# A change to a kernel

A Trainium2 kernel in raw Bass. Each change is traced through the code before it is run; then its result is given, and at the end why.

## The inputs

From the reference program:

~~~python
kernel_name = 'mk_decoder_preln_d1_seqx_r8_9a05ab'
~~~

The reference program's inputs, by name, type and shape:

~~~text
x: float32 [4, 256, 256]
ctx_512: float32 [4, 256, 64]
L0_attn_Wq: float32 [256, 1024]
L0_attn_Wk: float32 [256, 2048]
L0_attn_Wv: float32 [256, 2048]
L0_attn_Wb: float32 [256, 16]
L0_attn_Wa: float32 [256, 8]
L0_attn_A_log: float32 [8]
L0_attn_dt_bias: float32 [8]
L0_attn_conv_q_w: float32 [1024, 1, 4]
L0_attn_conv_k_w: float32 [2048, 1, 4]
L0_attn_conv_v_w: float32 [2048, 1, 4]
L0_attn_Wg: float32 [256, 1024]
L0_attn_norm_w: float32 [128]
L0_attn_Wo: float32 [1024, 256]
L0_xattn_Wq: float32 [64, 64]
L0_xattn_Wk: float32 [64, 64]
L0_xattn_gamma_raw: float32 []
L0_ffn_gate_w: float32 [8, 256]
L0_ffn_base_gate_up: float32 [256, 1408]
L0_ffn_base_down: float32 [704, 256]
L0_ffn_expert_gate_up: float32 [8, 256, 1408]
L0_ffn_expert_down: float32 [8, 704, 256]
~~~

## The kernel

This version passes the check below. Parts that the changes do not touch are left out, as marked.

~~~python
from contextlib import ExitStack
import numpy as np
import concourse.bass as bass
from concourse import mybir
F32 = mybir.dt.float32
ALU = mybir.AluOpType
ACT = mybir.ActivationFunctionType
P = 128
BATCH, SEQ, HID = 4, 256, 256
T = BATCH * SEQ
KT_H = HID // P
TT_N = T // P
HEADS, DH = 8, 128
STEPS = 64
CH = SEQ // STEPS
MU = 2 * STEPS
BC = BATCH * CH
NB = 32
BLOCKS = MU // NB
HALF = NB // 2
CONV = 4
EPS = 1e-5
CTX = 64
TOPK = int(SEQ * 0.3)
ROUNDS = -(-TOPK // 8)
LN_EXP = "natural_log_exp_and_others"
# ... lines 27 to 30 left out
def mask_table():
# ... lines 32 to 40 left out
    tt = np.arange(STEPS)[None, :]
    out["upto"] = ht <= tt
    out["seen"] = t // 2 <= tt
# ... lines 44 to 50 left out
    out["tiles"] = np.broadcast_to(np.arange(SLOT_TILES), (P, SLOT_TILES))
# ... lines 52 to 54 left out
MASK_AT = {}
# ... lines 56 to 60 left out
def some(v):
    return not isinstance(v, int) or v > 0
class Head:
    def __init__(self, h, par, use):
        self.h, self.par, self.use = h, par, use
# ... lines 66 to 73 left out
FIRST, BLOCKS_64, LAST = "first", "blocks of 64", "last"
# ... lines 75 to 77 left out
        3: {"B": [("vtok", 2)]},
        4: {"E": [("out", 1)], "B": [("gate", 0)]},
        5: {"B": [("vtok", 3)]},
        6: {"B": [("kend", 0)]},
        7: {"E": [("out", 2)]},
        8: {"B": [("kend", 1)]},
        9: {"B": [("kend", 2), ("gate", 1)]},
        10: {"B": [("p32", 0), ("p32", 1)], "E": [("out", 3)]},
        11: {"B": [("t32", 0), ("t32", 1)]},
        BLOCKS_64: {"B": [("x32", 0), ("x32", 1)]},
        LAST: {"B": [("p64", 0), ("p64", 1), ("t64", 0), ("t64", 1)]}}
PLACES = [FIRST] + list(range(12)) + [BLOCKS_64, LAST]
# ... lines 90 to 96 stand in the diff
    return [] if step < 2 else [step - 2] if step < HEADS else [HEADS - 2, HEADS - 1] if step == HEADS else []
def order_table():
    out = {}
    for step in range(HEADS + 3):
        for place in PLACES:
            for stage, items in items_at(place):
                if 0 <= step - LAG[stage] < HEADS:
                    for kind, n in items:
                        out[kind, step - LAG[stage], n] = len(out)
    return out
ORDER = order_table()
AT_ORDER = list(ORDER)
# ... lines 109 to 111 left out
def attention(nc, ctx, t, dram):
    sb, sem = t["sb"], t["sem"]
    masks, gam, gwT = t["masks"], t["gam"], t["gwT"]
    def mask(name, first=0, rows=P):
        at, n = MASK_AT[name]
        return masks[first:first + rows, at:at + n]
    ident, ones = mask("ident"), mask("ones")
    eps, one = (mask("scal")[:, i:i + 1] for i in (3, 4))
# ... lines 120 to 137 left out
    cwh = [sb(f"cwh{i}", [P, 5, CONV]) for i in range(2)]
# ... lines 139 to 161 left out
    kraw, qraw = kq[:, :, 0:MU], kq[:, :, MU:MU + STEPS]
    dx = sb("dx", [P, BC, STEPS])
    ex = sb("ex", [P, BC, STEPS])
    dm = sb("dm", [P, BC, STEPS])
    y = [sb(f"y{i}", [P, 2, SEQ]) for i in range(2)]
    g_sums = sb("g_sums", [P, 4, HEADS, BC])
    g_cols, g_rows = g_sums[:, 0, :, :], g_sums[:, 1, :, :].rearrange("p h n -> p (h n)")
    aT = sb("aT", [P, BATCH, CH, MU])
    TT = [sb(f"TT{i}", [P, BATCH, CH, MU]) for i in range(2)]
    X1 = sb("X1", [P, BC, NB])
    P32 = sb("P32", [P, BC, NB])
    XP = sb("XP", [P, BC, STEPS])
    blk = sb("blk", [P, NB, NB])
    inv = sb("inv", [P, HALF, NB])
    term = sb("term", [P, 136])
    a_blocks = nc.dram_tensor("a_blocks", (BC * BLOCKS * NB * NB,), F32, kind="Internal").ap()
    sums = nc.dram_tensor("sums", (HEADS * BC * STEPS,), F32, kind="Internal").ap()
    inverses = nc.dram_tensor("inverses", (BC * BLOCKS * NB * NB,), F32, kind="Internal").ap()
    bankA, bankB, bankN, bankC = t["banks"][0:2], t["banks"][2:5], t["banks"][5], t["banks"][6:8]
    zs = vraw[:, 0:BC // 2 * 24].rearrange("p (n c) -> p n c", c=24)
    zt = vraw[:, 512:512 + 384].rearrange("p (i n) -> p i n", i=3)
    flat = [w[:, :, :, :].rearrange("p b c n -> p (b c n)") for w in (kT[1], vtok[1], TT[1])]
    hT, kcT = flat[0][0:CTX, 0:T], flat[0][0:CTX, T:2 * T]
    qcT, ctok = flat[1][0:CTX, 0:T], flat[1][:, T:T + 512]
    wqk, wqkT = flat[1][0:CTX, T + 512:T + 640], flat[1][0:CTX, T + 640:T + 768]
    simout = flat[2]
    simw = [sb(f"simw{i}", [P, SEQ]) for i in range(2)]
    m8 = sb("m8", [P, 8])
    dr = sb("dr", [P, BC, STEPS])
    thr = t["thr"]
    zero = oT[:, 0, :]
    zero_done, slots_zeroed = sem("zero_done"), sem("slots_zeroed")
    t["slots_zeroed"] = slots_zeroed
# ... lines 195 to 236 left out
    conv_step = sem("conv_step")
# ... lines 238 to 254 left out
    osums_done = sem("osums_done")
    osums_turned = sem("osums_turned")
    factor_done = sem("factor_done")
    qe_done = sem("qe_done")
    b_mm = sem("b_mm")
    at_done = sem("at_done")
    qk_used = sem("qk_used")
    kend_done = sem("kend_done")
    vtok_done = sem("vtok_done")
    p32_done = sem("p32_done")
    t32_done = sem("t32_done")
    x32_done = sem("x32_done")
# ... lines 267 to 273 stand in the diff
    inv_out = sem("inv_out")
    x1_done = sem("x1_done")
    tt_in = sem("tt_in")
    tt_odd = sem("tt_odd")
    ks_mm = sem("ks_mm")
    r_done = sem("r_done")
    u_mm = sem("u_mm")
    u_done = sem("u_done")
    o_mm = sem("o_mm")
    o_done = sem("o_done")
    s_mm = sem("s_mm")
    s_done = sem("s_done")
    osq_done = sem("osq_done")
    oss_mm = sem("oss_mm")
    kt_copied = sem("kt_copied")
# ... lines 289 to 296 left out
    def raise_once(eng, who):
        for n in raised[who]:
            eng.sem_inc(n, 1)
    left = {"pair": qk_used, "kend": kend_done, "vtok": vtok_done, "p32": p32_done, "t32": t32_done, "x32": x32_done,
            "p64": p64_done, "t64": tt_done, "out": acc_done, "gate": gate_done}
    def bank_free(pe, kind, h, n):
        at = ORDER[kind, h, n] - B_BANKS
        if at >= 0:
            was, wh, wn = AT_ORDER[at]
            pe.wait_ge(left[was], PER_HEAD[was] * wh + wn + 1 + (1 if was == "out" else 0))
    def item_done(eng, kind, h, n):
        eng.wait_ge(b_mm, ORDER[kind, h, n] + 1)
# ... lines 309 to 314 stand in the diff
            sp.dma_start(acc[:, 2 * i:2 * i + 2, :], x_rows[:, 2 * i:2 * i + 2, :]).then_inc(x_in[i], 16)
        sp.dma_start(wab[:, :, 0:16], dram["Wb"].rearrange("(k p) n -> p k n", p=P)).then_inc(small_in, 16)
        sp.dma_start(wab[:, :, 16:24], dram["Wa"].rearrange("(k p) n -> p k n", p=P)).then_inc(small_in, 16)
        sp.dma_start(rows[:, 0, :], dram["A_log"].rearrange("(a n) -> a n", a=1).to_broadcast([P, HEADS])).then_inc(small_in, 16)
        sp.dma_start(rows[:, 1, :], dram["dt_bias"].rearrange("(a n) -> a n", a=1).to_broadcast([P, HEADS])).then_inc(small_in, 16)
        for i, (w, j) in enumerate((("cq", 0), ("ck", 0), ("ck", 1), ("cv", 0), ("cv", 1))):
            src = dram[w].rearrange("(j h p) a k -> j p h (a k)", p=P, h=HEADS)[j]
            sp.dma_start(cw[:, :, i, :], src).then_inc(small_in, 16)
        sp.dma_start(normw[:, :], dram["norm_w"].rearrange("(p a) -> p a", a=1)).then_inc(small_in, 16)
        sp.dma_start(ctok.rearrange("p (n d) -> p n d", d=CTX),
                     dram["ctx"].rearrange("b s d -> (b s) d").rearrange("(n p) d -> p n d", p=P)).then_inc(ctx_in, 16)
# ... lines 326 to 335 left out
        def tile_in(n):
            if n >= 2:
                sp.wait_ge(topk_step, 2 * ROUNDS * (n - 1))
            sp.dma_start(simw[n % 2][:, :], dram["sim"][n]).then_inc(sim_in[n % 2], 16)
        def tiles_out():
            for i in range(4):
                sp.wait_ge(ctx_used, 8 + i)
                sp.dma_start(dram["sim"][2 * i:2 * i + 2].rearrange("n p m -> p n m"),
                             simout[:, i * 512:(i + 1) * 512].rearrange("p (n m) -> p n m", n=2)).then_inc(sim_out, 16)
            sp.wait_ge(sim_out, 64)
        sp.wait_ge(zero_done, 1)
        for m in range(SLOT_TILES):
# ... lines 348 to 366 stand in the diff
                src = halves[i][A_h * BC // 2:(A_h + 1) * BC // 2, :].rearrange("(a n) t -> a (n t)", a=1)
                sp.dma_start(out[:, i * BC // 2:(i + 1) * BC // 2, :].rearrange("p n t -> p (n t)"),
                             src.to_broadcast([P, BC // 2 * STEPS])).then_inc(done, 16)
        def difference_rows(h):
            if h:
                sp.wait_ge(dm_done, h)
            rows_to(h, dr, dr_in)
        def decay_rows(h):
            if h:
                sp.wait_ge(qe_done, 2 * h)
            rows_to(h, ex, ex_in)
        def scatter(B):
            sp.wait_ge(inv_done, B.h + 1)
            for k in range(2):
                sp.dma_start(solved[k], inv[k * STEPS:(k + 1) * STEPS, :, :]).then_inc(inv_out, 16)
            sp.wait_ge(inv_out, 32 * (B.h + 1))
            sp.wait_ge(tt_zero, B.h + 1)
            for q in (0, 2, 1, 3):
                rows_ = slice(q * NB, (q + 1) * NB)
                sp.dma_start(TT[B.par][rows_, :, :, rows_].rearrange("p b c n -> p (b c) n"),
                             back[q]).then_inc(tt_odd if q % 2 else tt_in, 16)
        def step(A, B, C, E):
            s = number(A, B, C, E)
            if B:
                gather(B)
            if s == 1:
                decay_rows(1)
            if A and A.h < HEADS - 1:
                loads(A.h + 1)
            if 2 <= s <= HEADS:
                tile_in(s - 1)
            if s == HEADS:
                sp.wait_ge(at_done, 8 * HEADS)
                sp.wait_ge(qk_used, 8 * HEADS)
                sp.wait_ge(qe_done, 2 * HEADS)
# ... lines 402 to 404 left out
                sp.dma_start(t["simb"], dram["sim"].rearrange("n p m -> p n m")).then_inc(simb_in, 16)
# ... lines 406 to 431 left out
    def context_products(pe, first, end):
# ... lines 433 to 435 left out
        for i in range(first, end):
            bank = bankC[i % 2]
            if some(i - 1):
# ... lines 439 to 456 left out
    def context_copies(act, first, end):
        dst = [hT[:, 0:512], hT[:, 512:T], wqkT, qcT[:, 0:512], qcT[:, 512:T], kcT[:, 0:512], kcT[:, 512:T]] \
            + [simout[:, i * 512:(i + 1) * 512] for i in range(4)]
        for i, d in list(enumerate(dst))[first:end]:
            act.wait_ge(ctx_mm, i + 1)
            rows_, cols = d.shape[0], d.shape[1]
            nc.scalar.activation(d, bankC[i % 2][0:rows_, 0:cols], ACT.Copy).then_inc(ctx_used, 1)
    def tensor_program(pe):
# ... lines 465 to 482 left out
        def scalar_products():
            pe.wait_ge(g_done, 1)
            gf = g_sb[:, :, :].rearrange("p h n -> p (h n)")
            for i in range(2):
                half_ = slice(i * STEPS, (i + 1) * STEPS)
# ... lines 488 to 490 left out
            for k in range(4):
                for i in range(2):
                    half_ = slice(i * STEPS, (i + 1) * STEPS)
# ... lines 494 to 501 left out
        def proj(A, p):
# ... lines 503 to 507 left out
            if 30 * A.h + 3 * p > 3:
                pe.wait_ge(conv_step, 30 * A.h + 3 * p - 3)
# ... lines 510 to 519 left out
        def norm(A, i):
# ... lines 521 to 529 left out
            at = i % 4 * P
            for q in range(4):
                last = mm(bankN[32 * q:32 * q + 32, at:at + P], ones[:, 0:32],
                          sq[i % 2].rearrange("p (c t) -> p c t", t=P)[:, :, 32 * q:32 * q + 32], start=True, stop=True)
            last.then_inc(norm_mm, 1)
        def item(kind, n, X):
# ... lines 536 to 543 left out
            if kind in ("pair", "vtok", "kend"):
# ... lines 545 to 547 left out
                if kind == "kend":
                    pe.wait_ge(kt_copied, 4 * h + 4)
                for c in range(2 if kind == "pair" else CH):
                    out = bank[:, c * P:(c + 1) * P]
                    if kind == "pair":
                        last = mm(bank[:, c * (MU + STEPS):(c + 1) * (MU + STEPS)], kraw[:, 2 * n + c, :], kq[:, 2 * n + c, :], start=True, stop=True)
                    elif kind == "kend":
                        last = nc.tensor.transpose(out, kT[par][:, c, n, :], ident)
                    else:
                        at = (b * CH + c) * MU
                        last = nc.tensor.transpose(out, vraw[:, at:at + MU], ident)
                last.then_inc(b_mm, 1)
# ... lines 560 to 566 stand in the diff
                pe.wait_ge(p32_done, 2 * h + n + 1)
            elif kind == "x32":
                pe.wait_ge(t32_done, 2 * h + n + 1)
            elif kind == "p64":
                pe.wait_ge(x32_done, 2 * h + n + 1)
            else:
                pe.wait_ge(p64_done, 2 * h + n + 1)
            for k in range(BC // 2):
                m = n * (BC // 2) + k
                a_m, t_m = aT[:, m // CH, m % CH, :], TT[par][:, m // CH, m % CH, :]
                cols = slice(k * STEPS, (k + 1) * STEPS)
                if kind == "p32":
                    for g in range(2):
                        src, out = slice(2 * g * NB, (2 * g + 1) * NB), slice((2 * g + 1) * NB, (2 * g + 2) * NB)
                        last = mm(bank[out, k * NB:(k + 1) * NB], a_m[src, out], X1[src, m, :], start=True, stop=True)
                elif kind == "t32":
                    for g in range(2):
                        src, out = slice((2 * g + 1) * NB, (2 * g + 2) * NB), slice(2 * g * NB, (2 * g + 1) * NB)
                        last = mm(bank[out, k * NB:(k + 1) * NB], P32[src, m, :], t_m[src, src], start=True, stop=True)
# ... lines 586 to 592 left out
        def scan(C, slot):
            c, ph = slot // 3, slot % 3
            h, par = C.h, C.par
            if ph == 0 and c > 0:
                for b in range(BATCH):
                    if some(12 * h + 4 * c):
# ... lines 599 to 601 left out
            if ph == 1:
                if some(4 * h + c):
# ... lines 604 to 609 left out
                for b in range(BATCH):
                    if c > 0:
                        pe.wait_ge(r_done, 12 * h + 4 * (c - 1) + b + 1)
                    last = mm(bankC[1][:, b * P:(b + 1) * P], TT[par][:, b, c, :], R[:, b, :] if c else vtok[par][:, b, c, :],
# ... lines 614 to 642 left out
        def mix_turn(n):
            pe.wait_ge(am_done, 2 * (n // 2) + 2)
            if n < 2:
                pe.wait_ge(conv_step, 30 * HEADS)
            else:
                pe.wait_ge(mix_done, n - 1)
            for k in range(2):
                last = nc.tensor.transpose(bankA[n % 2][:, k * P:(k + 1) * P], t["am"][:, n // 2 * 2 + k, (n % 2) * P:(n % 2 + 1) * P], ident)
# ... lines 651 to 693 left out
    def scalar_program(act):
# ... lines 695 to 699 left out
        nc.scalar.preload_act_table_set(LN_EXP)
# ... lines 701 to 720 left out
        def scalar_values():
# ... lines 722 to 725 left out
            for i in range(2):
                v = bankC[i][:, 0:256].rearrange("p (i h n) -> p i h n", i=4, h=HEADS)
                ns = slice(i * BC // 2, (i + 1) * BC // 2)
# ... lines 729 to 731 left out
        def evac(A, p):
            act.wait_ge(proj_done, K_PROJ * A.h + p + 1)
            if some(10 * A.h + p - 1):
# ... lines 735 to 738 left out
            a(y[p % 2][:, :, :].rearrange("p b t -> p (b t)"), bankA[p % 2][:, :], ACT.Copy,
              scale=cwh[A.par][:, cb, 3:4]).then_inc(evac_done, 1)
        def silu(A, p):
            act.wait_ge(conv_step, 30 * A.h + 3 * p + 3)
            half = p % 2
            if p == 0 and some(A.h):
# ... lines 745 to 747 left out
            if p == 4 and some(A.h):
# ... lines 749 to 752 left out
            src, chunks, j = y[half][:, :, :].rearrange("p b t -> p (b t)"), slice(half * 8, half * 8 + 8), (0, 1, 0, 0, 1)[p // 2]
            if p // 2 == 2:
                out = qraw[:, chunks, :]
            elif p // 2 < 2:
                out = kraw[:, chunks, :].rearrange("p m (t j) -> p m t j", j=2)[:, :, :, j]
            else:
                out = dst[:, :].rearrange("p (t j) -> p t j", j=2)[:, half * 512:(half + 1) * 512, j]
            if p // 2 <= 2:
                src = src.rearrange("p (m t) -> p m t", t=STEPS)
            a(out, src, ACT.Silu).then_inc(silu_done, 1)
        def gates(B, i, bank):
            if B.h >= 2:
# ... lines 765 to 773 stand in the diff
                act.wait_ge(qk_used, 8 * A.h)
            a(dm[:, :, :], dr[:, :, :], ACT.Exp).then_inc(dm_done, 1)
        def square(A, i):
            if i >= 2:
                act.wait_ge(norm_mm, 6 * A.h + i - 1)
            if i == 0 and (not isinstance(A.h, int) or A.h >= 2):
                act.wait_ge(oss_mm, A.h - 1)
            act.wait_ge(silu_done, 10 * A.h + (4 if i < 4 else 6))
            src = kraw[:, 4 * i:4 * i + 4, :] if i < 4 else qraw[:, (i - 4) * 8:(i - 3) * 8, :]
            a(sq[i % 2].rearrange("p (m c) -> p m c", m=4 if i < 4 else 8), src, ACT.Square).then_inc(sq_done, 1)
        def out_square(C, head):
            act.wait_ge(o_done, 4 * C.h + 4)
# ... lines 786 to 788 left out
        def sigmoids():
            act.wait_ge(simb_in, 16)
            act.wait_ge(at_done, 8 * HEADS)
# ... lines 792 to 795 left out
            a(t["am"], t["simb"], ACT.Sigmoid, scale=1.0 / 16).then_inc(sig_done, 1)
            act.wait_ge(gam_done, 3)
            act.wait_ge(sig_done, 1)
            a(t["am"], t["am"], ACT.Copy, scale=gam[:, 2:3]).then_inc(sig_done, 1)
        def keep_k(B):
            for b in range(BATCH):
                if b == 0:
                    act.wait_ge(silu_done, 10 * B.h + 4)
                if b == 0 and (not isinstance(B.h, int) or B.h >= 2):
# ... lines 805 to 807 left out
        def item(kind, n, B):
# ... lines 809 to 812 left out
            if kind == "kend":
# ... lines 814 to 817 left out
                for b in range(BATCH):
                    at = b * CH + n
                    last = a(kend[:, b, n, :], bank[:, b * P:(b + 1) * P], ACT.Copy, scale=sh[B.par][:, 1, at:at + 1])
# ... lines 821 to 835 left out
            ms = slice(n * (BC // 2), (n + 1) * (BC // 2))
            full = bank[:, :].rearrange("p (m c) -> p m c", c=STEPS)
            tiles32 = bank[:, 0:BC // 2 * NB].rearrange("p (m c) -> p m c", c=NB)
            tt = TT[B.par][:, :, :, :].rearrange("p b c n -> p (b c) n")
            if kind == "p32":
                a(P32[32:64, ms, :], tiles32[32:64, :, :], ACT.Copy)
                a(P32[96:128, ms, :], tiles32[96:128, :, :], ACT.Copy).then_inc(p32_done, 1)
            elif kind == "t32":
                a(tt[0:32, ms, 32:64], tiles32[0:32, :, :], ACT.Copy)
                a(tt[64:96, ms, 96:128], tiles32[64:96, :, :], ACT.Copy).then_inc(t32_done, 1)
            elif kind == "x32":
                a(XP[0:64, ms, :], full[0:64, :, :], ACT.Copy).then_inc(x32_done, 1)
            elif kind == "p64":
                a(XP[64:128, ms, :], full[64:128, :, :], ACT.Copy).then_inc(p64_done, 1)
            else:
                a(tt[0:64, ms, 64:128], full[0:64, :, :], ACT.Copy).then_inc(tt_done, 1)
# ... lines 852 to 858 left out
                    act.wait_ge(og_step, C.h + 1)
                    act.wait_ge(osq_done, C.h + 1)
                a(oT[:, :, c * STEPS:(c + 1) * STEPS], bankC[1][:, 0:BATCH * STEPS].rearrange("p (b t) -> p b t", b=BATCH),
                  ACT.Copy).then_inc(o_done, 1)
        def step(A, B, C, E):
            stages = {"A": A, "B": B, "C": C, "E": E}
            def fill(place):
                for stage, items in items_at(place):
                    if stages[stage]:
                        for kind, n in items:
                            item(kind, n, stages[stage])
# ... lines 870 to 878 stand in the diff
                if C:
                    scan(C, slot)
                if s == 0 and slot == 0:
                    gate_values()
                fill(slot)
# ... lines 884 to 894 stand in the diff
                if A and 5 <= slot <= 10:
                    square(A, slot - 5)
                if A and slot < 10:
                    evac(A, slot)
            fill(BLOCKS_64)
            if C:
                out_square(C, A.h if A else HEADS - 1)
            fill(LAST)
        run_heads(step)
    def vector_program(dve):
        v = nc.vector
# ... lines 906 to 939 left out
        def conv(A, p, taps):
            cb = PROJ[p // 2]
            src = bankA[p % 2][:, :].rearrange("p (b t) -> p b t", b=2)
            for k in taps:
                if k == 1:
                    dve.wait_ge(evac_done, 10 * A.h + p + 1)
                else:
                    dve.wait_ge(conv_step, 30 * A.h + 3 * p + k - 1)
                v.scalar_tensor_tensor(out=y[p % 2][:, :, k:], in0=src[:, :, 0:SEQ - k], scalar=cwh[A.par][:, cb, 3 - k:4 - k],
                                       in1=y[p % 2][:, :, k:], op0=ALU.mult, op1=ALU.add).then_inc(conv_step, 1)
        def topk(n, first, end):
            w = simw[n % 2][:, :]
            for k in range(first, end):
                if k == 0:
                    dve.wait_ge(sim_in[n % 2], 16 * (n // 2 + 1))
                if some(2 * ROUNDS * n + k):
                    dve.wait_ge(topk_step, 2 * ROUNDS * n + k)
                if k == 2 * ROUNDS - 1:
                    at = (TOPK - 1) % 8
                    ins = v.tensor_copy(thr[:, n:n + 1], m8[:, at:at + 1])
                elif k % 2 == 0:
                    ins = v.max(out=m8[:, :], in_=w)
                else:
                    ins = v.match_replace(out=w, in_to_replace=m8[:, :], in_values=w, imm_value=-3.0e38)
                ins.then_inc(topk_step, 1)
# ... lines 965 to 980 left out
        def fold_beta(A):
            if some(A.h):
# ... lines 983 to 992 left out
        def item(kind, n, B):
# ... lines 994 to 997 left out
            if kind == "out":
                out_add(B, n, bank)
                return
            b, cs = n // 2, slice(n % 2 * 2, n % 2 * 2 + 2)
            both = bank[:, 0:2 * (MU + STEPS)].rearrange("p (c x) -> p c x", c=2)
            if n == 0:
                dve.wait_ge(fold_done, B.h + 1)
            v.tensor_tensor(aT[:, b, cs, :].rearrange("p c (t j) -> p c t j", j=2), both[:, :, 0:MU].rearrange("p c (t j) -> p c t j", j=2),
                            dx[:, 2 * n:2 * n + 2, :].rearrange("p c (n a) -> p c n a", a=1).to_broadcast([P, 2, STEPS, 2]),
                            ALU.mult).then_inc(at_done, 1)
            if n == 0 and B.h >= 2:
                dve.wait_ge(o_mm, 4 * (B.h - 1) + 1)
            v.tensor_tensor(mq[B.par][:, b, cs, :], both[:, :, MU:MU + STEPS], dm[:, 2 * n:2 * n + 2, :], ALU.mult).then_inc(qk_used, 1)
        def turn_blocks(B):
            dve.wait_ge(tt_in, 8 * BLOCKS * (B.h + 1))
# ... lines 1013 to 1021 stand in the diff
            if ph == 0 and c > 0:
                if some(3 * h + c):
                    dve.wait_ge(ks_mm, 3 * h + c)
                for b in range(BATCH):
                    v.scalar_tensor_tensor(out=R[:, b, :], in0=bankC[0][:, b * P:(b + 1) * P],
                                           scalar=sh[par][:, 0, b * CH + c:b * CH + c + 1], in1=vtok[par][:, b, c, :],
                                           op0=ALU.mult, op1=ALU.add).then_inc(r_done, 1)
            if ph == 1:
                dve.wait_ge(u_mm, 4 * h + c + 2)
                if c == 0:
                    if some(4 * h):
# ... lines 1033 to 1048 left out
        def mix_mask(n):
            if n == 0:
                dve.wait_ge(sig_done, 2)
            dve.wait_ge(topk_step, 2 * ROUNDS * (n + 1))
            v.scalar_tensor_tensor(out=t["am"][:, n, :], in0=t["simb"][:, n, :], scalar=thr[:, n:n + 1], in1=t["am"][:, n, :],
                                   op0=ALU.is_ge, op1=ALU.mult).then_inc(am_done, 1)
        def mix_add(n):
            dve.wait_ge(am_turned, n + 1)
            dve.wait_ge(am_done, n + 1)
            v.tensor_tensor(t["simb"][:, n, :], t["am"][:, n, :], bankA[n % 2][:, 0:SEQ], ALU.add).then_inc(mix_done, 1)
# ... lines 1059 to 1077 left out
        def step(A, B, C, E):
# ... lines 1079 to 1087 left out
            s, tiles = number(A, B, C, E), tiles_of(number(A, B, C, E))
            for slot in range(12):
                if s == 0 and slot == 0:
                    gate_sums()
                if s == 0 and slot == 1:
                    gate_ends()
                if A and 1 <= slot <= 10:
                    conv(A, slot - 1, (1,))
                if C:
                    scan(C, slot)
                if A and 1 <= slot <= 10:
                    conv(A, slot - 1, (2, 3))
                fill(slot)
                if tiles and slot == 0:
# ... lines 1102 to 1112 stand in the diff
                    mix_add(slot - 3)
                if B and slot == 9:
                    turn_blocks(B)
                if A and slot == 10:
                    norm_sum(A, 0)
                    fold_beta(A)
                if A and slot == 11:
# ... lines 1120 to 1125 stand in the diff
        run_heads(step)
    def gpsimd_program(pool):
        g = nc.gpsimd
# ... lines 1129 to 1140 stand in the diff
            if some(4 * A.h):
                pool.wait_ge(vtok_done, 4 * A.h)
            g.tensor_tensor(kn[:, :], ksum[:, :], half.to_broadcast([P, BC]), ALU.pow).then_inc(kn_done, 1)
        def out_rms(E):
            pool.wait_ge(osums_done, E.h + 1)
            g.tensor_tensor(factor[:, :], factor[:, :], minus_half.to_broadcast([P, TT_N]), ALU.pow).then_inc(factor_done, 1)
        def differences(h):
            pool.wait_ge(dr_in, 32 * (h + 1))
            if h == 0:
                pool.wait_ge(cols_done, 2)
            g.tensor_tensor(dr[:, :, :], dr[:, :, :], g_cols[:, h, :].rearrange("p (n a) -> p n a", a=1).to_broadcast([P, BC, STEPS]),
                            ALU.subtract).then_inc(dr_step, 1)
# ... lines 1153 to 1155 left out
        def fold_beta(A):
# ... lines 1157 to 1159 left out
            if h:
                pool.wait_ge(at_done, 8 * h)
            g.tensor_tensor(dx[:, :, :], dm[:, :, :], minus_beta[:, :].rearrange("p (n a) -> p n a", a=1).to_broadcast([P, BC, STEPS]),
                            ALU.mult).then_inc(fold_done, 1)
        def scalars(A):
            h = A.h
            if not isinstance(h, int) or h >= 2:
# ... lines 1167 to 1172 left out
        def q_decay(A):
            for i in range(2):
                pool.wait_ge(silu_done, 10 * A.h + 5 + i)
                if i == 0:
                    pool.wait_ge(ex_done, A.h + 1)
                    if not isinstance(A.h, int) or A.h >= 2:
                        if some(4 * (A.h - 1)):
                            pool.wait_ge(o_mm, 4 * (A.h - 1) + 1)
                g.tensor_tensor(qE[A.par][:, 2 * i:2 * i + 2, :, :].rearrange("p b c t -> p (b c) t"), qraw[:, i * 8:(i + 1) * 8, :],
                                ex[:, i * 8:(i + 1) * 8, :], ALU.mult).then_inc(qe_done, 1)
        def clear(B):
            if B.h == 1:
                pool.wait_ge(sim_out, 64)
            elif B.h >= 2:
                pool.wait_ge(u_mm, 4 * (B.h - 1) + 1)
            stale = TT[B.par][:, :, :, 3 * NB:].rearrange("p b c n -> p (b c) n")
            g.memset(stale if B.h >= 2 else TT[B.par][:, :, :, :].rearrange("p b c n -> p (b c n)"), 0.0).then_inc(tt_zero, 1)
        def unit(B):
            n = 3 + 2 * (NB - 1) - 1
            if B.h:
                pool.wait_ge(inv_out, 32 * B.h)
            g.memset(inv[:, :, :], 0.0).then_inc(inv_step, 1)
            pool.wait_ge(inv_step, n * B.h + 1)
            for k in range(2):
                half_ = inv[k * STEPS:(k + 1) * STEPS, :, :]
                g.affine_select(out=half_, in_=half_, pattern=[[-2, HALF], [1, NB]], compare_op=ALU.not_equal, fill=1.0, base=-k,
                                channel_multiplier=0).then_inc(inv_step, 1)
# ... lines 1200 to 1206 stand in the diff
                pool.wait_ge(inv_step, n * B.h + 2 * j + 3)
                g.tensor_tensor(step_term, inv[:, 0:r, j:j + 1].to_broadcast([P, r, k]), blk[:, j:j + 1, j + 1:].to_broadcast([P, r, k]),
                                ALU.mult).then_inc(inv_step, 1)
                pool.wait_ge(inv_step, n * B.h + 2 * j + 4)
                g.tensor_tensor(inv[:, 0:r, j + 1:], inv[:, 0:r, j + 1:], step_term, ALU.add).then_inc(inv_done if j == NB - 2 else inv_step, 1)
        def step(A, B, C, E):
# ... lines 1213 to 1221 stand in the diff
            if E:
                out_rms(E)
            if B:
                invert(B)
            if A:
                if A.h == 0:
                    pool.wait_ge(scal_done, 4)
                    g.tensor_scalar(scal[:, :, 0, :], scal[:, :, 0, :], -1.0, None, ALU.mult).then_inc(scal_done, 1)
                    pool.wait_ge(scal_done, 5)
                fold_beta(A)
# ... lines 1232 to 1237 stand in the diff
    return {"sync": sync_program, "pe": tensor_program, "act": scalar_program, "dve": vector_program, "pool": gpsimd_program}
FF = 704
FFH = FF // 2
FT = -(-FF // P)
FT_ROWS = [min(P, FF - k * P) for k in range(FT)]
WAYS = EXPERTS + 1
BACK_EARLY = 8
BASE_FIRST = 6
def feed_forward(nc, t, dram):
    sb, sem, acc, thr = t["sb"], t["sem"], t["acc"], t["thr"]
    gu = t["banks"][0:4]
    tr = t["banks"][4:6]
    dn = t["banks"][6:8]
    masks, gam, gwT = t["masks"], t["gam"], t["gwT"]
    at, _ = MASK_AT["ident"]
    ident = masks[:, at:at + P]
    at, _ = MASK_AT["scal"]
    eps = masks[:, at + 3:at + 4]
    iota = masks[:, at + 8:at + 16]
    ones_m, later = (masks[:, MASK_AT[n][0]:MASK_AT[n][0] + P] for n in ("ones", "strict"))
    tile_no, filled = (masks[:, MASK_AT[n][0]:MASK_AT[n][0] + MASK_AT[n][1]] for n in ("tiles", "filled"))
# ... lines 1259 to 1273 left out
    slot = sb("f_slot", [P, 2, TT_N], mybir.dt.uint32)
    expf = sb("f_expf", [P, SLOT_TILES])
    expi = sb("f_expi", [P, SLOT_TILES], mybir.dt.int32)
    xg = [sb(f"f_xg{i}", [P, HID]) for i in range(2)]
    xgT = [sb(f"f_xgT{i}", [P, KT_H, P]) for i in range(2)]
    yb = [sb(f"f_yb{i}", [P, HID]) for i in range(2)]
    back = [sb(f"f_back{i}", [P, HID]) for i in range(4)]
    x2T = sb("f_x2T", [P, KT_H, T])
    sg = sb("f_sg", [P, 2, FFH])
    av = sb("f_act", [P, 2, FF])
    aT = sb("f_actT", [P, 2, FT, P])
    wgu = sb("f_wgu", [P, WAYS, KT_H, 2 * FF])
    wdn = sb("f_wdn", [P, WAYS, FT, HID])
    last_w = wgu[:, WAYS - 1, :, :].rearrange("p k n -> p (k n)")
# ... lines 1288 to 1294 stand in the diff
    f_x2 = sem("f_x2")
    f_ln2 = sem("f_ln2")
    f_xn2 = sem("f_xn2")
    f_x2t_mm = sem("f_x2t_mm")
    f_x2t = sem("f_x2t")
    f_fix = sem("f_fix")
    f_lg_mm = sem("f_lg_mm")
    f_route = sem("f_route")
    f_shift = sem("f_shift")
    f_picked = sem("f_picked")
    f_stats = sem("f_stats")
# ... lines 1306 to 1328 left out
    def free(eng):
        eng.wait_ge(t["acc_done"], 4 * HEADS + 1)
    def sync_program(sp):
        free(sp)
        def fetch(m, par, use):
            if not isinstance(m, int) or m >= 2:
# ... lines 1335 to 1360 left out
        for par in range(2):
# ... lines 1362 to 1376 left out
    def tensor_program(pe):
# ... lines 1378 to 1397 left out
        def gate_up(job, xt, e, part):
            for c in (2 * part, 2 * part + 1):
                at = (c % 2) * FF + (c // 2) * FFH
                if some(job):
                    pe.wait_ge(f_act, 2 * job - 1 + c // 2)
                for k in range(KT_H):
                    last = mm(gu[c][:, 0:FFH], xt[:, k, :], wgu[:, e, k, at:at + FFH], start=k == 0, stop=k == 1)
# ... lines 1405 to 1409 left out
        def routed(m, par):
            e = pe.value_load(expi[0:1, m:m + 1] if isinstance(m, int) else expi[0:1, bass.ds(m, 1)], min_val=0, max_val=EXPERTS - 1)
# ... lines 1412 to 1414 left out
        def turn_job(job, par, e, products, turn=None):
# ... lines 1416 to 1418 left out
            for half in range(2):
                if some(job):
# ... lines 1421 to 1434 left out
            if isinstance(job, int) and job == 1:
                pe.wait_ge(f_slots, 1)
            elif not isinstance(job, int) or job >= 2:
                pe.wait_ge(f_add, job - 1)
            pe.wait_ge(f_at, 2 * job + 2)
            for k in range(FT):
                rows = FT_ROWS[k]
                last = mm(dn[par][:, 0:HID], aT[0:rows, par, k, :], wdn[0:rows, e, k, :], start=k == 0, stop=k == FT - 1)
# ... lines 1443 to 1460 left out
        with pe.Fori(0, JOBS // 2) as i:
            e0 = pe.value_load(expi[0:1, bass.ds(2 * i, 1)], min_val=0, max_val=EXPERTS - 1) + 1
# ... lines 1463 to 1470 left out
    def scalar_program(act):
        a = nc.scalar.activation
        free(act)
        nc.scalar.preload_act_table_set(LN_EXP)
        def inv_std(i, g):
            k = 2 * i + g
            cols = slice(g * TT_N // 2, (g + 1) * TT_N // 2)
# ... lines 1478 to 1498 left out
        def silu(job, half):
            act.wait_ge(f_gu_mm, 4 * job + 2 * half + 1)
            if some(job):
                act.wait_ge(f_act, 2 * job - 1 + half)
            a(sg[:, half, :], gu[2 * half][:, 0:FFH], ACT.Silu).then_inc(f_silu, 1)
        def copy_t(job, par, turn=None):
            if not isinstance(job, int) or job >= 2:
                act.wait_ge(f_dn_mm, job - 1)
            for half in range(2):
# ... lines 1508 to 1510 left out
                if half == 0:
                    a(aT[:, par, 0:3, :].rearrange("p k c -> p (k c)"), tr[0][:, 0:3 * P], ACT.Copy).then_inc(f_at, 1)
                else:
                    a(aT[:, par, 3:5, :].rearrange("p k c -> p (k c)"), tr[1][:, 0:2 * P], ACT.Copy)
                    a(aT[0:FT_ROWS[-1], par, 5, :], tr[1][0:FT_ROWS[-1], 2 * P:3 * P], ACT.Copy).then_inc(f_at, 1)
        def turn_job(job, par, turn=None):
# ... lines 1517 to 1529 left out
    def vector_program(dve):
# ... lines 1531 to 1533 left out
        count = [0]
# ... lines 1535 to 1538 left out
        def moments(i, g):
            tiles = range(g * TT_N // 2, (g + 1) * TT_N // 2)
            for n in tiles:
# ... lines 1542 to 1544 left out
            for n in tiles:
                dve.wait_ge(f_stats, TT_N * i + n + 1)
                v.bn_aggr(mv[:, i, n, :], stats[:, n, :]).then_inc(f_mv, 1)
        def shifts(g):
            cols = slice(g * TT_N // 2, (g + 1) * TT_N // 2)
# ... lines 1550 to 1554 left out
        def mixed(g):
            for n in range(g * TT_N // 2, (g + 1) * TT_N // 2):
                dve.wait_ge(t["mix_done"], n + 1)
                v.scalar_tensor_tensor(out=acc[:, n, :], in0=acc[:, n, :], scalar=shift[:, 1, n:n + 1], in1=simb[:, n, :], op0=ALU.mult,
                                       op1=ALU.add).then_inc(f_x2, 1)
        def center(g):
            cols = slice(g * TT_N // 2, (g + 1) * TT_N // 2)
# ... lines 1562 to 1602 left out
        def place():
# ... lines 1604 to 1610 left out
            counts, tiles, ends, begin = (start[:, i, :] for i in range(4))
# ... lines 1612 to 1614 left out
            link(v.tensor_reduce(out=tiles, in_=grid[:, 0:EXPERTS, :], axis=mybir.AxisListType.X, op=ALU.add))
            link(v.tensor_copy(ends[:, 0:1], tiles[:, 0:1]))
            for e in range(1, EXPERTS):
                link(v.tensor_tensor(ends[:, e:e + 1], ends[:, e - 1:e], tiles[:, e:e + 1], ALU.add))
            link(v.tensor_tensor(begin, ends, tiles, ALU.subtract))
# ... lines 1620 to 1630 left out
        def gated(job, par):
            for half in range(2):
                dve.wait_ge(f_silu, 2 * job + half + 1)
                dve.wait_ge(f_gu_mm, 4 * job + 2 * half + 2)
                if half == 0 and not (isinstance(job, int) and job < 2):
# ... lines 1636 to 1648 left out
        def add_back(k):
            n, j = k // 2, k % 2
            dve.wait_ge(back_in[k % 4], 16 * (k // 4 + 1))
            if some(k):
                dve.wait_ge(f_back, k)
            v.scalar_tensor_tensor(out=acc[:, n, :], in0=back[k % 4][:, :], scalar=small[:, 2 + j, n:n + 1], in1=acc[:, n, :],
# ... lines 1655 to 1682 left out
    def gpsimd_program(pool):
# ... lines 1684 to 1691 left out
        for n in range(TT_N):
            for j in range(2):
                g.indirect_dma_start(out=rows_x, out_offset=bass.IndirectOffsetOnAxis(ap=slot[:, j, n:n + 1], axis=0),
# ... lines 1695 to 1697 left out
        for k in range(2 * TT_N):
            if k >= 4:
                pool.wait_ge(f_back, k - 3)
            g.indirect_dma_start(out=back[k % 4][:, :], out_offset=None, in_=rows_y,
                                 in_offset=bass.IndirectOffsetOnAxis(ap=slot[:, k % 2, k // 2:k // 2 + 1], axis=0)).then_inc(back_in[k % 4], 16)
# ... lines 1703 to 1706 left out
        t["sem"] = lambda name: ctx.enter_context(nc.semaphore(name))
# ... lines 1708 to 1746 left out
def kernel(**inputs):
# ... lines 1748 to 1753 left out
    for short, name in NAMES.items():
# ... lines 1755 to 1758 left out
        dram[short] = nc.dram_tensor(f"in_{short}", a.shape, _mybir.dt.from_np(a.dtype), kind="ExternalInput").ap()
    table = _np.concatenate([MASKS[k] for k in MASKS], axis=1)
    arrays["in_masks"] = table
    dram["masks"] = nc.dram_tensor("in_masks", table.shape, F32, kind="ExternalInput").ap()
    dram["sim"] = nc.dram_tensor("similarities", (TT_N, P, SEQ), F32, kind="Internal").ap()
    dram["slots_x"] = nc.dram_tensor("slots_x", (SLOT_TILES, P, HID), F32, kind="Internal").ap()
    dram["slots_y"] = nc.dram_tensor("slots_y", (JOBS, P, HID), F32, kind="Internal").ap()
    dram["out"] = nc.dram_tensor("out_0", (BATCH, SEQ, HID), F32, kind="ExternalOutput").ap()
# ... lines 1767 to 1769 left out
~~~

## The check

Each version is built for the chip and then run in the instruction-level simulator with its race detector on. The run must end, and the outputs must be finite and agree with the reference within bounds. A version can fail by a data race, a semaphore race, a deadlock, NaN or inf, wrong values, a read of memory that it has not written, or a refusal by the build. The simulator fills memory that was never written with NaN and refuses most reads of bytes that still belong to an earlier tile. The race detector takes semaphore waits and drains, with what follows from them, as order. Queue order serves between TensorE's matmuls and transposes, except in the row-tile case below; on another engine it does not order a compute instruction's write after an earlier compute instruction's read, whatever the distance. It also counts as data races, when nothing orders them, two engines on one PSUM bank and 32-partition quadrant, reads included; two matmuls from different row tiles of one tiling mode into one bank and quadrant; and two Pool instructions in which different Q7 cores both read or both write the same 16 partitions, the cores being counted from each operand's start partition. A wait on an engine's compute instruction covers its earlier compute instructions. Most reads of SBUF or PSUM bytes last written under another tensor's name are refused, padding included.

## Change 1, to the kernel above

~~~diff
--- before.py
+++ after.py
@@ -90,7 +90,7 @@
 LAG = {"A": 0, "B": 1, "C": 2, "E": 3}
 B_BANKS = 3
 SCALARS_AT = 3
-EXP_AT = {0: 7, 1: 2}
+EXP_AT = {0: 10, 1: 8}
 def items_at(place):
     return FILL.get(place, {}).items()
 def tiles_of(step):
@@ -267,7 +267,8 @@
     p64_done = sem("p64_done")
     tt_done = sem("tt_done")
     tt_zero = sem("tt_zero")
-    a_out = sem("a_out")
+    a_out0 = sem("a_out0")
+    a_out1 = sem("a_out1")
     blk_in = sem("blk_in")
     inv_step = sem("inv_step")
     inv_done = sem("inv_done")
@@ -309,6 +310,10 @@
     def head_weights(i, h):
         w, j = (("Wq", 0), ("Wk", 0), ("Wk", 1), ("Wv", 0), ("Wv", 1))[i]
         return dram[w].rearrange("(k p) (j h n) -> p k j h n", p=P, n=DH, h=HEADS)[:, :, j, h, :]
+    diag = a_blocks.rearrange("(n q r i) -> q r n i", n=BC, q=BLOCKS, r=NB)
+    def block_out(eng, u, q):
+        rows_ = slice(q * NB, (q + 1) * NB)
+        return eng.dma_start(diag[q][:, 8 * u:8 * u + 8, :], aT[rows_, 2 * u:2 * u + 2, :, rows_].rearrange("p b c n -> p (b c) n"))
     def sync_program(sp):
         x_rows = dram["x"].rearrange("b s d -> (b s) d").rearrange("(n p) d -> p n d", p=P)
         for i in range(4):
@@ -348,19 +353,20 @@
             sp.dma_start(dram["slots_x"][m], zero).then_inc(slots_zeroed, 16)
         for k in range(KT_H):
             sp.dma_start(gwT[:, k, :], dram["gate_w"].rearrange("e (k p) -> k p e", p=P)[k], allow_slow_non_contiguous=True).then_inc(mix_in, 16)
-        diag = a_blocks.rearrange("(n q r i) -> q r n i", n=BC, q=BLOCKS, r=NB)
         blocks = a_blocks.rearrange("(p x) -> p x", x=NB * NB)
         solved = inverses.rearrange("(p r k i) -> k p r i", k=2, r=HALF, i=NB)
         back = inverses.rearrange("(n q r i) -> q r n i", n=BC, q=BLOCKS, r=NB)
         def gather(B):
             for u in range(2):
                 sp.wait_ge(at_done, 8 * B.h + 4 * u + 4)
-                for q in range(BLOCKS):
-                    rows_ = slice(q * NB, (q + 1) * NB)
-                    sp.dma_start(diag[q][:, 8 * u:8 * u + 8, :], aT[rows_, 2 * u:2 * u + 2, :, rows_].rearrange("p b c n -> p (b c) n")).then_inc(a_out, 16)
-            sp.wait_ge(a_out, 32 * BLOCKS * (B.h + 1))
-            for k in range(2):
-                sp.dma_start(blk[k * STEPS:(k + 1) * STEPS, :, :].rearrange("p r i -> p (r i)"), blocks).then_inc(blk_in, 16)
+                for q in range(BLOCKS if u == 0 else BLOCKS // 2):
+                    block_out(sp, u, q).then_inc((a_out0, a_out1)[u], 16)
+            for u in range(2):
+                sp.wait_ge((a_out0, a_out1)[u], 16 * BLOCKS * (B.h + 1))
+                for k in range(2):
+                    at = STEPS // 2 * u
+                    sp.dma_start(blk[k * STEPS + at:k * STEPS + at + STEPS // 2, :, :].rearrange("p r i -> p (r i)"),
+                                 blocks[at:at + STEPS // 2, :]).then_inc(blk_in, 16)
         halves = sums.rearrange("(i p t) -> i p t", i=2, t=STEPS)
         def rows_to(A_h, out, done):
             for i in range(2):
@@ -560,7 +566,7 @@
                 return
             if kind == "p32":
                 pe.wait_ge(at_done, 8 * h + 4 * n + 4)
-                pe.wait_ge(x1_done, 2 * h + 2)
+                pe.wait_ge(x1_done, 4 * h + 2 * n + 2)
             elif kind == "t32":
                 if n == 0:
                     pe.wait_ge(tt_odd, 8 * BLOCKS * (h + 1))
@@ -765,9 +771,12 @@
                 act.wait_ge(og_step, B.h)
             a(gate[B.par][:, i * 512:(i + 1) * 512], bank[:, :], ACT.Silu).then_inc(gate_done, 1)
         def decays(A):
-            nc.scalar.preload_act_table_set(LN_EXP)
             act.wait_ge(ex_in, 32 * (A.h + 1))
             a(ex[:, :, :], ex[:, :, :], ACT.Exp).then_inc(ex_done, 1)
+        def gather(B):
+            act.wait_ge(at_done, 8 * B.h + 8)
+            for q in range(BLOCKS // 2, BLOCKS):
+                block_out(act, 1, q).then_inc(a_out1, 16)
         def pair_decays(A):
             act.wait_ge(dr_step, 2 * A.h + 2)
             if A.h:
@@ -870,9 +879,11 @@
             s = number(A, B, C, E)
             fill(FIRST)
             if A and s not in EXP_AT:
+                nc.scalar.preload_act_table_set(LN_EXP)
                 decays(A)
             if B:
                 keep_k(B)
+                gather(B)
             for slot in range(12):
                 if A and s not in EXP_AT and slot == 0:
                     pair_decays(A)
@@ -884,11 +895,11 @@
                 if s == 0 and slot == SCALARS_AT:
                     scalar_values()
                 if slot == EXP_AT.get(s, -1):
+                    pair_decays(A)
                     decays(A)
-                    pair_decays(A)
                 if s == 1 and slot < 11:
                     context_copies(act, slot, slot + 1)
-                if s == HEADS and slot == 7:
+                if s == HEADS and slot == 3:
                     sigmoids()
                 if A and 2 <= slot:
                     silu(A, slot - 2)
@@ -1013,9 +1024,11 @@
             if B.h:
                 item_done(dve, "p32", B.h - 1, 1)
             tt = TT[B.par][:, :, :, :].rearrange("p b c n -> p (b c) n")
-            for g in range(2):
-                rows_ = slice(2 * g * NB, (2 * g + 1) * NB)
-                v.transpose(X1[rows_, :, :], tt[rows_, :, rows_]).then_inc(x1_done, 1)
+            for n in range(2):
+                ms = slice(n * BC // 2, (n + 1) * BC // 2)
+                for g in range(2):
+                    rows_ = slice(2 * g * NB, (2 * g + 1) * NB)
+                    v.transpose(X1[rows_, ms, :], tt[rows_, ms, rows_]).then_inc(x1_done, 1)
         def scan(C, slot):
             c, ph = slot // 3, slot % 3
             h, par = C.h, C.par
@@ -1102,11 +1115,12 @@
                     topk(tiles[0], 0, 5 if A else 8)
                 if A and tiles and slot == 2:
                     topk(tiles[0], 5, 9)
-                if not A and tiles and slot == 5:
-                    topk(tiles[0], 8, 2 * ROUNDS)
-                if not A and tiles and slot == 9:
+                if not A and tiles and 1 <= slot <= 3:
+                    topk(tiles[0], 4 * slot + 4, 4 * slot + 8)
+                if not A and tiles and slot == 4:
                     gamma_parts()
-                    topk(tiles[1], 0, 2 * ROUNDS)
+                if not A and tiles and 4 <= slot <= 8:
+                    topk(tiles[1], 2 * slot - 8, 2 * slot - 6)
                 if s == HEADS + 1 and slot < TT_N:
                     mix_mask(slot)
                 if s == HEADS + 1 and 3 <= slot < 3 + TT_N:
@@ -1120,6 +1134,8 @@
                     if tiles:
                         topk(tiles[0], 9, 2 * ROUNDS)
                     norm_sum(A, 1)
+            if not A and tiles:
+                topk(tiles[1], 10, 2 * ROUNDS)
             fill(LAST)
             if C:
                 out_gate(C)
@@ -1129,12 +1145,10 @@
         g.memset(zero, 0.0).then_inc(zero_done, 1)
         pool.wait_ge(masks_in, 16)
         pool.wait_ge(small_in, 160)
-        def start(A):
-            h = A.h
-            if not isinstance(h, int) or h >= 2:
-                if some(30 * (h - 1)):
-                    pool.wait_ge(conv_step, 30 * (h - 1))
-            g.tensor_copy(cwh[A.par][:, :, :].rearrange("p a k -> p (a k)"),
+        def taps(h):
+            if h >= 2:
+                pool.wait_ge(conv_step, 30 * (h - 1))
+            g.tensor_copy(cwh[h % 2][:, :, :].rearrange("p a k -> p (a k)"),
                           cw[:, :, :, :].rearrange("p h a k -> p h (a k)")[:, h, :]).then_inc(cwh_done, 1)
         def norm(A):
             pool.wait_ge(sums_done, 6 * A.h + 4)
@@ -1200,7 +1214,7 @@
             pool.wait_ge(inv_step, n * B.h + 3)
         def invert(B):
             n = 3 + 2 * (NB - 1) - 1
-            pool.wait_ge(blk_in, 32 * (B.h + 1))
+            pool.wait_ge(blk_in, 64 * (B.h + 1))
             for j in range(NB - 1):
                 r, k = j // 2 + 1, NB - 1 - j
                 step_term = term[:, 0:r * k].rearrange("p (r i) -> p r i", i=k)
@@ -1213,9 +1227,9 @@
             if B and B.h:
                 clear(B)
                 unit(B)
-            if A:
-                start(A)
             if A and A.h == 0:
+                taps(0)
+                taps(1)
                 clear(A)
                 unit(A)
                 differences(0)
@@ -1232,6 +1246,8 @@
                 norm(A)
                 scalars(A)
                 q_decay(A)
+                if 1 <= A.h < HEADS - 1:
+                    taps(A.h + 1)
                 if A.h < HEADS - 1:
                     differences(A.h + 1)
         run_heads(step)
@@ -1288,7 +1304,7 @@
     prev_w = wgu[:, WAYS - 2, :, :].rearrange("p k n -> p (k n)")
     third_w = wgu[:, WAYS - 3, :, :].rearrange("p k n -> p (k n)")
     simb = last_w[:, 0:2048].rearrange("p (n m) -> p n m", n=TT_N)
-    t["simb"], t["am"] = simb, prev_w[:, 0:2048].rearrange("p (n m) -> p n m", n=TT_N)
+    t["simb"], t["am"] = simb, prev_w[:, 416:416 + 2048].rearrange("p (n m) -> p n m", n=TT_N)
     xn2 = third_w[:, 0:2048].rearrange("p (n m) -> p n m", n=TT_N)
     f_mv = sem("f_mv")
     f_rstd = sem("f_rstd")
~~~

### Trace

1. The hunks, in order.
- `EXP_AT` becomes {0: 10, 1: 8}: the Exp calls of steps 0 and 1 move later on ScalarE.
- `a_out` splits into `a_out0` and `a_out1`.
- `diag` and the new `block_out` move to the outer scope.
- The sync `gather` issues 4 + 2 stores, then four loads of 32 partitions into `blk`, counted on `blk_in`.
- p32 on TensorE waits for `x1_done` at `4h + 2n + 2`.
- `decays` loses its table preload. A ScalarE `gather` issues two DMAs on `a_out1`.
- The ScalarE step moves the preload, calls `gather(B)`, swaps `pair_decays` and `decays`, and moves `sigmoids` from slot 7 to slot 3.
- `turn_blocks` makes four transposes.
- Step 8's `topk` calls and `gamma_parts` are spread differently.
- `start` becomes `taps`, issued earlier: `cwh`, `cwh_done`, `conv_step`.
- `invert` waits for `blk_in` at 64(h+1).
- `am` moves to `prev_w[:, 416:2464]`.

2. Do the store counts match? `BLOCKS = 128 // 32 = 4`. `a_out0` gets 4 × 16 = 64 per head. `a_out1` gets 2 × 16 from sync (q = 0, 1) and 2 × 16 from ScalarE (q = 2, 3). The wait `16 * BLOCKS * (B.h + 1)` is 64 at head 0, 256 at head 3 and 512 at head 7, the full count each time. Could ScalarE's stores of head h+1 fill head h's count? They follow `at_done >= 8(h+1) + 8`, and those pair items come after `turn_blocks(h)` on VectorE, which follows `tt_in`, `inv_done` and `blk_in` of head h. The same chain orders those stores after the loads that read `a_blocks`.

3. Do the loads read what was stored? In `blocks`, row p = n·4 + q. Stores with u = 0 cover n = 0..7, rows 0..31; u = 1 covers rows 32..63. With `at = 32u` the load reads `blocks[at:at + 32]` into partitions 0..31, 64..95, then 32..63, 96..127. Each load follows its own semaphore. Four loads give 64 on `blk_in`, which equals the new wait in `invert`. The overwrite of `blk` comes after `scatter(B)` of the previous head waited on `inv_done`; the call of `scatter` is in lines left out.

4. What does the wait on `at_done` cover? `at_done` counts one per pair, 8 per head, yet u = 0 waits `8h + 4` for n = 0..7 of `aT`. Each pair writes two chunks (`cs`), so four pairs give eight chunks: consistent. ScalarE waits `8h + 8` for the second half.

5. Can the new ScalarE wait `at_done >= 8h + 8` block? It sits after `fill(FIRST)`, `decays(A)` and `keep_k(B)`, before slot 0. All eight pair items must finish without later ScalarE work of that step. Printed `FILL` rows for slots 3 to 11 hold no pair and start at vtok 2 and out 1; the rows FIRST to 2 are left out. They must hold eight pairs, vtok 0 and 1, and out 0. Through `bank_free`, a pair waits for the item three places earlier. If a pair followed a vtok item of slot 0 or later by three places, ScalarE would hold the copy behind its own wait. The printed lines do not show such an order. At step 1, `fold_done` and `dm` come from step 0 work, all ahead of this wait.

6. Is the read of `aT` by ScalarE's DMAs ordered before the next head's write? The chain of step 2 runs through sync's wait on `a_out1` at the full count, so the reads are complete before `turn_blocks(h)` and the later pair items.

7. Does moving the Exp calls create a cycle? Step 0, slot 10: `pair_decays` waits `dr_step >= 2`, from `differences(0)` early in the Pool step. `decays` waits `ex_in >= 32`. Consumers include Pool's `fold_beta`, which also follows VectorE's at slot 10, and `q_decay` through `ex_done`. VectorE has issued conv p = 9 before its `fold_beta`, so silu 8 and 9 are not blocked. Step 1, slot 8: `pair_decays` waits `dr_step >= 4` and `qk_used >= 8`; `decays` waits `ex_in >= 64`, from `decay_rows(1)` after sync's `gather(B)`, which now needs ScalarE's `gather`, issued before slot 0. `differences(1)` waits `dr_in >= 64`, after `dm_done >= 1` from step 0. Each wait points backward. The table preload is gone for these two steps; the Trainium skill, "ScalarE: Activation LUTs", says a compiler pass places a load before each activation needing one, and the kernel already mixes Silu with Exp.

8. `turn_blocks`: n = 0 increments `x1_done` to 4h + 2 for chunks 0..7, n = 1 to 4h + 4 for chunks 8..15. p32 item n reads `X1[src, m, :]` with m = 8n + k, and waits 2, 4 at head 0 and 30, 32 at head 7. The overwrite guard `item_done(dve, "p32", B.h - 1, 1)` stays. The input is 32 partitions × 8 × 32, whole 32×32 blocks. No other user of `x1_done` is printed.

9. `topk`: TOPK = 76, ROUNDS = 10, 20 steps. At s = 8, tile 6 runs 0..7 in slot 0, then 8..11, 12..15, 16..19 in slots 1 to 3. Tile 7 runs 0..1 at slot 4 up to 8..9 at slot 8, then 10..19 after the loop. Both are complete and in order. `tile_in(7)` waits `topk_step >= 120`, met in step 7, and is issued ahead of sync's s == HEADS waits. `gamma_parts` moves to slot 4; its body is left out.

10. `taps`: order is 0, 1 in step 0, then h+1 at the end of steps 1..6, so `cwh_done` counts keep their meaning and arrive earlier. `taps(2)` overwrites `cwh[0]` after `conv_step >= 30`; `taps(7)` waits 180, the end of head 5. The evac read of the same buffer is covered because conv k = 1 waits `evac_done`.

11. `sigmoids` at slot 3 of step 8: it waits `simb_in`, `at_done >= 64`, and `gam_done >= 3`. `gamma_parts` is at VectorE slot 4, after `scan` and `fill` of slots up to 4. Scan slot 4 (c = 1, ph = 1) needs `u_mm`, from `r_done` of slot 3 and TensorE's wait at `some(4 * h + c)`, which points at work of chunk 0; ScalarE's `scan(C, 3)` and `fill(3)` come before `sigmoids`. The gap is one slot, against two before (7 against 9). Tile 7's start follows `gamma_parts`. No printed cycle appears.

12. `am`: `prev_w` has 2 × 1408 = 2816 columns; 2464 is inside. The memory of `wgu` appears shared with attention tiles, judging by `free` and the waits around `simb`. Three waits inside `sigmoids` are left out, as is the layout. The write now happens four slots earlier, at a shifted range, so its order against live tiles of heads 6 and 7 cannot be formed from the printed lines. The sigmoid writes all of `am` before any read under that name.

13. Weighing. Every printed count agrees with its wait, and no certain fault was found. Open possibilities, in rank: a race on the shifted and earlier `am` write (step 12), then a deadlock at ScalarE's new `at_done` wait (step 5); both depend on omitted lines. The riskiest printed new access is the half load of `blocks[32:64]` fed from two queues, closed by `sp.wait_ge((a_out0, a_out1)[u], 16 * BLOCKS * (B.h + 1))`. The forecast is a pass, with moderate confidence.

Verdict before the run: it passes the check (chance of passing: 62 in 100).

### Result

The version passed the check. It also gave the right result on a Trainium2 chip.

## Why change 1 passed

A near version was refused by the build:

~~~text
ValueError: I-115: neuron-cc cannot compile the DMA traced at kernel.py:313. Its destination access pattern on blk is [[32, 32], [1024, 8], [1, 32]] ([step, count] in elements, after Bass reshaped it to match the other side), starting at element 0. Dim 0 has a step of 32, but dim 0 on SB visits partitions, which are 1024 elements apart in this tensor. To stay inside one partition, make that partition dim 0 with a count of 1 and put the steps in later dims, for example tile[p : p + 1, :].rearrange("o (a b) -> o a b", b=...). To visit several partitions, step a multiple of 1024 elements, or issue one DMA for each step of dim 0.
  line 1771, in kernel: r = _run(nc, [arrays], core_ids=[0])
~~~

From that version to this one (the hunks that bear on the fault; 16 others are left out):

~~~diff
--- before.py
+++ after.py
@@ -175,5 +175,7 @@
     inv = sb("inv", [P, HALF, NB])
     term = sb("term", [P, 136])
+    a_blocks = nc.dram_tensor("a_blocks", (BC * BLOCKS * NB * NB,), F32, kind="Internal").ap()
     sums = nc.dram_tensor("sums", (HEADS * BC * STEPS,), F32, kind="Internal").ap()
+    inverses = nc.dram_tensor("inverses", (BC * BLOCKS * NB * NB,), F32, kind="Internal").ap()
     bankA, bankB, bankN, bankC = t["banks"][0:2], t["banks"][2:5], t["banks"][5], t["banks"][6:8]
     zs = vraw[:, 0:BC // 2 * 24].rearrange("p (n c) -> p n c", c=24)
@@ -306,16 +311,8 @@
         w, j = (("Wq", 0), ("Wk", 0), ("Wk", 1), ("Wv", 0), ("Wv", 1))[i]
         return dram[w].rearrange("(k p) (j h n) -> p k j h n", p=P, n=DH, h=HEADS)[:, :, j, h, :]
-    def rows_first(a):
-        return bass.AP(a.tensor, a.offset, [a.ap[1], a.ap[0], a.ap[2]])
-    def block_in(eng, k, u, q):
+    diag = a_blocks.rearrange("(n q r i) -> q r n i", n=BC, q=BLOCKS, r=NB)
+    def block_out(eng, u, q):
         rows_ = slice(q * NB, (q + 1) * NB)
-        at = k * STEPS + q * BC + 8 * u
-        return eng.dma_start(rows_first(blk[at:at + 8, :, :]),
-                             aT[rows_, 2 * u:2 * u + 2, :, rows_].rearrange("p b c n -> p (b c) n"))
-    def block_back(eng, B, k, q):
-        rows_ = slice(q * NB, (q + 1) * NB)
-        at = k * STEPS + q * BC
-        return eng.dma_start(TT[B.par][q * NB + k:(q + 1) * NB:2, :, :, rows_].rearrange("p b c n -> p (b c) n"),
-                             rows_first(inv[at:at + BC, :, :]))
+        return eng.dma_start(diag[q][:, 8 * u:8 * u + 8, :], aT[rows_, 2 * u:2 * u + 2, :, rows_].rearrange("p b c n -> p (b c) n"))
     def sync_program(sp):
         x_rows = dram["x"].rearrange("b s d -> (b s) d").rearrange("(n p) d -> p n d", p=P)
@@ -357,9 +354,18 @@
         for k in range(KT_H):
             sp.dma_start(gwT[:, k, :], dram["gate_w"].rearrange("e (k p) -> k p e", p=P)[k], allow_slow_non_contiguous=True).then_inc(mix_in, 16)
+        blocks = a_blocks.rearrange("(p x) -> p x", x=NB * NB)
+        solved = inverses.rearrange("(p r k i) -> k p r i", k=2, r=HALF, i=NB)
+        back = inverses.rearrange("(n q r i) -> q r n i", n=BC, q=BLOCKS, r=NB)
         def gather(B):
             for u in range(2):
                 sp.wait_ge(at_done, 8 * B.h + 4 * u + 4)
-                for q in range(BLOCKS):
-                    block_in(sp, 0, u, q).then_inc(blk_in, 16)
+                for q in range(BLOCKS if u == 0 else BLOCKS // 2):
+                    block_out(sp, u, q).then_inc((a_out0, a_out1)[u], 16)
+            for u in range(2):
+                sp.wait_ge((a_out0, a_out1)[u], 16 * BLOCKS * (B.h + 1))
+                for k in range(2):
+                    at = STEPS // 2 * u
+                    sp.dma_start(blk[k * STEPS + at:k * STEPS + at + STEPS // 2, :, :].rearrange("p r i -> p (r i)"),
+                                 blocks[at:at + STEPS // 2, :]).then_inc(blk_in, 16)
         halves = sums.rearrange("(i p t) -> i p t", i=2, t=STEPS)
         def rows_to(A_h, out, done):
@@ -762,12 +772,10 @@
             a(gate[B.par][:, i * 512:(i + 1) * 512], bank[:, :], ACT.Silu).then_inc(gate_done, 1)
         def decays(A):
-            nc.scalar.preload_act_table_set(LN_EXP)
             act.wait_ge(ex_in, 32 * (A.h + 1))
             a(ex[:, :, :], ex[:, :, :], ACT.Exp).then_inc(ex_done, 1)
         def gather(B):
-            for u in range(2):
-                act.wait_ge(at_done, 8 * B.h + 4 * u + 4)
-                for q in range(BLOCKS):
-                    block_in(act, 1, u, q).then_inc(blk_in, 16)
+            act.wait_ge(at_done, 8 * B.h + 8)
+            for q in range(BLOCKS // 2, BLOCKS):
+                block_out(act, 1, q).then_inc(a_out1, 16)
         def pair_decays(A):
             act.wait_ge(dr_step, 2 * A.h + 2)
~~~

The most exposed place is the regrouping of the diagonal blocks of `aT` into `blk`, now in halves and from two queues. It holds because the reordering stays on the DRAM side. `block_out` writes through `diag`, and each load lands in a partition slice of `blk` rearranged `"p r i -> p (r i)"`, so dim 0 steps whole partitions of 32 × 32 = 1024 elements. The order comes from the code: `sp.wait_ge((a_out0, a_out1)[u], 16 * BLOCKS * (B.h + 1))` asks for 64 per head, all four stores of a half, two of them from ScalarE when u = 1.

The near version skipped DRAM. `block_in` wrote to `rows_first(blk[at:at + 8, :, :])`, which swaps dims 0 and 1 and gives the pattern `[[32, 32], [1024, 8], [1, 32]]` that the message reports on `blk` for I-115. The rule is in the message: dim 0 on SB visits partitions, so a step of 32 is refused. The Trainium skill, "DMA: Bandwidth & Descriptors", agrees: the partition comes from dim 0 only, the plain transposed form is rejected, and the blocking is to be done with separate DMAs or on the DRAM side. It adds that other patterns stepping partitions in a later dim build and mis-address; not run here.

The trace in hindsight. The forecast was right. Steps 2 and 3 decided it: the waits 64, 256, 512 and rows 0..31, 32..63 recount correctly. No step checked dim 0 of the new `blk` destinations, the rule that stopped the near version. Step 12 is unsupported in "Three waits inside `sigmoids` are left out": four lines are left out, contents unprinted. Step 5's list of the omitted `FILL` rows was inferred, not read. Steps 3 (`scatter` call), 5, 9, 11 and 12 rested on left-out lines. The pass settles both open doubts for the check: no race was reported on the shifted `am`, and ScalarE's `at_done` wait did not deadlock.

To carry over. When a change adds or reshapes DMAs that regroup blocks across partitions, check that dim 0 of each SBUF-side pattern steps whole partitions with the reordering on the DRAM side. Where the stores that a wait needs come from two queues on one semaphore, check that the wait equals the full count of those stores and that later stores cannot fill it.
